# A change to a kernel

A Trainium2 kernel in Tile for eight cores. Each change is traced through the code before it is run; then its result is given, and at the end why.

## The inputs

From the reference program:

~~~python
kernel_name = 'mk_adj_preln_d4_adj_r2_753952'
~~~

The reference program's inputs, by name, type and shape, before any split over the cores:

~~~text
x: bfloat16 [1354, 256]
adj: bfloat16 [1354, 1354]
L0_gnn_Wq: bfloat16 [256, 256]
L0_gnn_bq: bfloat16 [256]
L0_gnn_Wk: bfloat16 [256, 256]
L0_gnn_bk: bfloat16 [256]
L0_gnn_Wv: bfloat16 [256, 256]
L0_gnn_bv: bfloat16 [256]
L1_gnn_W_sa: bfloat16 [256, 256]
L1_gnn_a_sa: bfloat16 [1, 512]
L1_gnn_W_gcnb: bfloat16 [256, 256]
L1_gnn_b_gcnb: bfloat16 [256]
L1_gnn_Wa: bfloat16 [1, 512]
L1_gnn_ba: bfloat16 [1]
L1_gnn_Wb: bfloat16 [1, 512]
L1_gnn_bb: bfloat16 [1]
L2_gnn_W: bfloat16 [256, 256]
L2_gnn_b: bfloat16 [256]
L3_gnn_W: bfloat16 [256, 256]
L3_gnn_U: bfloat16 [256, 256]
~~~

## The kernel

This version passes the check below.

~~~python
import numpy as np
import ml_dtypes
import concourse.bass as bass
from concourse import mybir
BF = mybir.dt.bfloat16
F32 = mybir.dt.float32
AF = mybir.ActivationFunctionType
OP = mybir.AluOpType
AX = mybir.AxisListType
N, D, NC = 1354, 256, 8
Q = 170
NT = (96, 74)
WT = (96, 80)
NCH = (6, 5)
C0 = (0, 6)
C = 11
BIG = 1.0e30
BANKS = ((0, 3), (3, 3), (6, 3), (9, 2))
ALL = [list(range(NC))]
def input_shard_spec():
    return {}
def _slot_tables():
    pad = np.zeros((128, 5), np.float32)
    p = np.arange(128)
    r, a = p // 16, p % 16
    for c in range(5):
        l = 96 + 5 * a + c
        pad[(l >= Q) | (r * Q + l >= N), c] = -BIG
    diag = np.full((128, C, Q), 1000.0, np.float32)
    for i in range(Q):
        a_i, c_i = (i // 6, i % 6) if i < 96 else ((i - 96) // 5, 6 + (i - 96) % 5)
        diag[:, c_i, i] = p - a_i
    pid16 = np.repeat(16.0 * np.arange(8, dtype=np.float32), 128)[:, None]
    bf = ml_dtypes.bfloat16
    return pad.astype(bf), diag.astype(bf), pid16.astype(np.float32)
def kernel(tc, ins, outs):
    with tc.manual_schedule():
        _body(tc, ins, outs)
def _body(tc, ins, outs):
    nc = tc.nc
    out = outs[0]
    pe, dve, act, pool, sp = nc.tensor, nc.vector, nc.scalar, nc.gpsimd, nc.sync
    pad_np, diag_np, pid_np = _slot_tables()
    pad_d = nc.inline_tensor(pad_np, name="padtab")
    diag_d = nc.inline_tensor(diag_np, name="diagtab")
    pid_d = nc.inline_tensor(pid_np, name="pidtab")
    pid = sp.partition_id()
    why = "partition_id is 0..7"
    def within(v, lo, hi):
        return nc.s_assert_within(v, lo, hi, skip_runtime_bounds_check_because=why)
    row0 = sp.snap(pid * Q)
    row1 = sp.snap(pid * Q + 96)
    row2 = within(sp.snap(pid * Q + 164 - (pid // 7) * 6), 164, 1348)
    with tc.sbuf_pool(name="sb", bufs=1) as sb, tc.psum_pool(name="ps", bufs=1) as ps:
        def S(shape, dt, name):
            return sb.tile(shape, dt, name=name)
        def bank(name, dt=F32):
            return ps.tile([128, 512 if dt == F32 else 1024], dt, name=name, tag="st", bufs=4)
        def acc(name):
            return ps.tile([128, 512], F32, name=name, tag="acc", bufs=2)
        def small(name, dt=F32):
            return ps.tile([128, 512 if dt == F32 else 1024], dt, name=name, tag="sm", bufs=2)
        xt = S([96, 2, D], BF, "xt")
        sp.dma_start(out=xt[0:96, 0, :], in_=ins["x"][bass.ds(row0, 96), :])
        sp.dma_start(out=xt[0:68, 1, :], in_=ins["x"][bass.ds(row1, 68), :])
        sp.dma_start(out=xt[68:74, 1, :], in_=ins["x"][bass.ds(row2, 6), :])
        W = {}
        def wtile(nm):
            W[nm] = S([128, 2, D], BF, nm + "_s")
        def loadw(nm, eng):
            if nm not in W:
                wtile(nm)
            eng.dma_start(out=W[nm][:], in_=ins[nm][:, :].rearrange("(k p) f -> p k f", p=128))
        def loadr(nm, n, eng):
            W[nm] = S([1, n], BF, nm + "_s")
            src = ins[nm]
            src = src[:].unsqueeze(0) if len(src.shape) == 1 else src[:, :]
            eng.dma_start(out=W[nm][:], in_=src)
        loadw("L0_gnn_Wq", act)
        loadw("L0_gnn_Wk", act)
        warm_src = S([128, 512], BF, "warm_src")
        dve.memset(warm_src[:], 0.0)
        warm_act = S([1, 2], F32, "warm_act")
        act.activation(warm_act[:, 0:1], warm_src[0:1, 0:1], AF.Exp)
        def warm(n, cols=512):
            w = acc("warm")
            for _ in range(n):
                pe.matmul(w[:, 0:cols], warm_src[:, 0:128], warm_src[:, 0:cols], start=True, stop=True)
        loadw("L0_gnn_Wv", act)
        ident = S([128, 128], BF, "ident")
        onesb = S([128, 176], BF, "onesb")
        mhalf = S([128, 2], F32, "mhalf")
        pool.memset(onesb[:], 1.0)
        pool.affine_select(ident[:], onesb[:, 0:128], pattern=[[-1, 128]], compare_op=OP.is_equal,
                           fill=0.0, base=0, channel_multiplier=1)
        pool.memset(mhalf[:], -0.5)
        ident2 = S([128, 128], BF, "ident2")
        dve.tensor_scalar(ident2[:], ident[:], 2.0, None, OP.mult)
        adjn = S([96, 2, NC * Q], BF, "adjn")
        pool.memset(adjn[:, :, N:NC * Q], 0.0)
        adj = ins["adj"]
        sp.dma_start(out=adjn[0:96, 0, 0:N], in_=adj[bass.ds(row0, 96), :])
        sp.dma_start(out=adjn[0:68, 1, 0:N], in_=adj[bass.ds(row1, 68), :])
        sp.dma_start(out=adjn[68:74, 1, 0:N], in_=adj[bass.ds(row2, 6), :])
        loadr("L0_gnn_bq", D, sp)
        padc = S([128, 5], BF, "padc")
        sp.dma_start(out=padc[:], in_=pad_d[:, :])
        loadw("L1_gnn_W_sa", sp)
        loadr("L1_gnn_a_sa", 512, sp)
        loadr("L0_gnn_bv", D, sp)
        loadr("L1_gnn_Wa", 512, sp)
        loadr("L1_gnn_Wb", 512, sp)
        loadr("L1_gnn_ba", 1, sp)
        loadr("L1_gnn_bb", 1, sp)
        pid16 = S([128, 1], F32, "pid16")
        sp.dma_start(out=pid16[:], in_=pid_d[bass.ds(sp.snap(pid * 128), 128), :])
        hn = [S([96, 2, D], BF, f"hn{i}") for i in range(4)]
        yn = S([96, 2, D], BF, "yn")
        ht = {i: S([128, 2, 176], BF, f"ht{i}") for i in (0, 1, 3)}
        gh = [[S([128, NCH[t], D], BF, f"gh{i}{t}") for t in range(2)] for i in range(4)]
        gt0 = [S([128, 2, NC, WT[t]], BF, f"gta{t}") for t in range(2)]
        gt3 = [S([128, 2, NC, WT[t]], BF, f"gtd{t}") for t in range(2)]
        go = [S([NT[t], NC, D], BF, f"go{t}") for t in range(2)]
        gs = [S([66, NC, WT[t]], BF, f"gs{t}") for t in range(2)]
        srow = S([65, 2, 176], BF, "srow")
        mrow = S([66, Q], BF, "mrow")
        wlr = S([128, 2, 2, 65], BF, "wlr")
        adjb = [S([96, 2, NC, WT[t]], BF, f"adjb{t}") for t in range(2)]
        pool.memset(ht[0][:, :, Q:176], 0.0)
        for t in range(2):
            pool.memset(adjb[1][:, t, :, 74:80], 0.0)
        pool.memset(hn[0][64:96, 1, :], 0.0)
        warm(6)
        shared = [g[:] for gg in gh for g in gg] + [g[:] for g in gt0 + gt3 + go] + [g[64:66] for g in gs]
        with tc.collective(replica_groups=ALL, sems=16, shared_outs=shared) as cc:
            sem = list(cc.sems)
            nsem = [0]
            def send(dst, src, pattern, acquire, **sizes):
                s = sem[nsem[0]]
                nsem[0] += 1
                kw = {"sizes": sizes} if sizes else {}
                inc = cc.remote_dma_broadcast_einops(dst, src, remote_sem=s, repeat=pattern, **kw)
                return (s, inc, acquire)
            def arrive(*tokens):
                for s, inc, acquire in tokens:
                    cc.wait_inc(s, inc, acquire=acquire)
            def send_rows(g, h, t):
                w = WT[t]
                return send(g[t][:], h[0:w, t, :], "R (a c) f -> S (R a) c f", [g[t][:]], a=16, c=NCH[t])
            def send_t(g, h, t):
                return send(g[t][:], h[:, :, t * 96:t * 96 + WT[t]], "R p k f -> S p k R f", [g[t][:]])
            def key_t(g, k, c):
                t = 0 if c < 6 else 1
                return g[t][:, k].rearrange("p r f -> p (r f)")[:, c - C0[t]::NCH[t]]
            def key_n(g, c):
                t = 0 if c < 6 else 1
                return g[t][:, c - C0[t]]
            def layernorm(i, src, pre, post, mid=None):
                st, mv, ve, rs, xc = [], [], [], [], []
                for t in range(2):
                    st.append(S([96, 6], F32, f"st{i}{t}"))
                    mv.append(S([96, 2], F32, f"mv{i}{t}"))
                    ve.append(S([96, 1], F32, f"ve{i}{t}"))
                    rs.append(S([96, 1], F32, f"rs{i}{t}"))
                    xc.append(S([96, D], F32, f"xc{i}{t}"))
                def stats(t):
                    dve.bn_stats(st[t][0:NT[t]], src[0:NT[t], t, :])
                def rstd(t):
                    n = NT[t]
                    dve.bn_aggr(mv[t][0:n], st[t][0:n])
                    dve.tensor_scalar(ve[t][0:n], mv[t][0:n, 1:2], 1e-5, None, OP.add)
                    pool.tensor_tensor(rs[t][0:n], ve[t][0:n], mhalf[0:n, 0:1], OP.pow)
                def center(t):
                    n = NT[t]
                    dve.tensor_scalar(xc[t][0:n], src[0:n, t, :], mv[t][0:n, 0:1], 0.0, OP.subtract, OP.max)
                pre(0)
                stats(0)
                rstd(0)
                pre(1)
                center(0)
                stats(1)
                act.mul(hn[i][0:96, 0, :], xc[0][:], rs[0][:])
                send0 = post(0)
                rstd(1)
                if send0:
                    send0()
                center(1)
                if mid:
                    mid()
                dve.tensor_scalar(hn[i][0:74, 1, :], xc[1][0:74], rs[1][0:74], None, OP.mult)
                send1 = post(1)
                if send1:
                    send1()
            def transpose_own(i, t, eng):
                n = NT[t]
                pt = small(f"pt{i}{t}", BF)
                v = pt[:, 0:192].rearrange("p (k f) -> p k f", k=2)
                for k in range(2):
                    pe.transpose(v[:, k, 0:n], hn[i][0:n, t, k * 128:k * 128 + 128], ident[0:n, 0:n])
                dst = ht[i][:, :, t * 96:t * 96 + n]
                if eng is act:
                    act.copy(dst, v[:, :, 0:n])
                else:
                    dve.tensor_copy(dst, v[:, :, 0:n])
            def col_of(row_ap, n, p, off):
                for j in range(n):
                    pe.matmul(p[:, off + j:off + j + 1], row_ap[:, j * 128:(j + 1) * 128], onesb[0:1, 0:1],
                              start=True, stop=True, skip_group_check=True)
            def transpose_w(w, dst, tag):
                p = small(tag, BF)
                v = p[:, 0:512].rearrange("p (k f) -> p k f", k=2)
                for dk in range(2):
                    for ek in range(2):
                        pe.transpose(v[:, dk, ek * 128:ek * 128 + 128], w[:, ek, dk * 128:dk * 128 + 128], ident[:])
                act.copy(dst[:], v)
            def matw(lw, rw, dst, scale, tag):
                p = acc(tag)
                v = p[:].rearrange("p (k f) -> p k f", k=2)
                for dk in range(2):
                    for ek in range(2):
                        pe.matmul(v[:, dk, :], lw[:, ek, dk * 128:dk * 128 + 128], rw[:, ek, :],
                                  start=(dk == 0 and ek == 0), stop=(dk == 1 and ek == 1), skip_group_check=True)
                act.mul(dst[:], v, scale)
            def queries(m, hT, tag, bias=None):
                p = acc(tag)
                v = p[:, 0:2 * Q].rearrange("p (k f) -> p k f", k=2)
                for mk in range(2):
                    for k in range(2):
                        pe.matmul(v[:, mk, :], m[:, k, mk * 128:mk * 128 + 128], hT[:, k, 0:Q],
                                  start=(mk == 0 and k == 0), stop=(mk == 1 and k == 1), skip_group_check=True)
                g = S([128, 2, Q], BF, tag + "s")
                if bias is not None:
                    for mk in range(2):
                        dve.tensor_scalar(g[:, mk, :], v[:, mk, :], bias[:, mk:mk + 1], None, OP.add)
                else:
                    dve.tensor_copy(g[:], v)
                return g
            Wq, Wk = W["L0_gnn_Wq"], W["L0_gnn_Wk"]
            m0 = S([128, 2, D], BF, "m0")
            matw(Wq, Wk, m0, 1.0 / 16.0, "m0p")
            wvT = S([128, 2, D], BF, "wvT")
            bqc = S([128, 2], BF, "bqc")
            c0 = S([128, 2], F32, "c0")
            e_t0, e_h1, e_h2, e_t3 = [], [], [], []
            adjt = S([128, C, Q], BF, "adjt")
            def adj_blocks(t):
                n = NT[t]
                v = adjn[0:n, t, :].rearrange("p (r f) -> p r f", r=NC)
                dve.tensor_copy(adjb[0][0:n, t], v[:, :, 0:96])
                dve.tensor_copy(adjb[1][0:n, t, :, 0:74], v[:, :, 96:Q])
            def post0(t):
                transpose_own(0, t, act)
                warm(2)
                return lambda: e_t0.append(send_t(gt0, ht[0], t))
            transpose_w(W["L0_gnn_Wv"], wvT, "wvp")
            warm(2)
            layernorm(0, xt, lambda t: None, post0, lambda: adj_blocks(0))
            adj_blocks(1)
            e_h0 = [send_rows(gh[0], hn[0], t) for t in range(2)]
            bqp = small("bqp")
            col_of(W["L0_gnn_bq"], 2, bqp, 0)
            act.copy(bqc[:], bqp[:, 0:2])
            warm(1)
            c0p = small("c0p")
            for m in range(2):
                for k in range(2):
                    pe.matmul(c0p[:, m:m + 1], Wk[:, k, m * 128:m * 128 + 128], bqc[:, k:k + 1],
                              start=(m == 0 and k == 0), stop=(m == 1 and k == 1), skip_group_check=True)
            act.mul(c0[:], c0p[:, 0:2], 1.0 / 16.0)
            late = ("L1_gnn_W_gcnb", "L2_gnn_W", "L3_gnn_W", "L3_gnn_U")
            for nm in late:
                wtile(nm)
                pool.memset(W[nm][:, 0, 0:1], 0.0)
            adjc = S([128, 11, 176], BF, "adjc")
            pool.memset(adjc[:, :, 0:6], 0.0)
            pool.memset(adjc[:, :, 170:176], 1.0)
            pool.memset(adjc[:, 10, :], 0.0)
            diagt = S([128, C, Q], BF, "diagt")
            pool.memset(diagt[:, 0, 0:1], 0.0)
            loadw("L1_gnn_W_gcnb", sp)
            loadr("L1_gnn_b_gcnb", D, sp)
            loadr("L2_gnn_b", D, sp)
            sp.dma_start(out=diagt[:], in_=diag_d[:, :, :])
            o7 = sp.snap((pid // 7) * 6)
            dst0 = within(sp.snap(6 - o7), 0, 6)
            colv = adj[:, bass.ds(within(sp.snap(row0 - o7), 0, 1184), Q)]
            sp.dma_start(out=adjc[:, 0:10, bass.ds(dst0, Q)],
                         in_=colv[0:1280, :].rearrange("(c p) i -> p c i", p=128))
            sp.dma_start(out=adjc[0:74, 10, bass.ds(dst0, Q)], in_=colv[1280:1354, :])
            for nm in late[1:]:
                loadw(nm, sp)
            for i in range(1, 4):
                pool.memset(hn[i][64:96, 1, :], 0.0)
            pool.memset(yn[64:96, 1, :], 0.0)
            pool.memset(ht[3][:, :, Q:176], 0.0)
            for t in range(2):
                pool.memset(gs[t][0:64], 0.0)
                pool.memset(gs[t][0:1], 1.0)
                pool.memset(gs[t][32:33], 1.0)
            pool.memset(srow[64:65], 0.0)
            pool.memset(mrow[:], 0.0)
            pool.memset(mrow[64:66, :], 1.0)
            pool.memset(wlr[:], 0.0)
            g0 = queries(m0, ht[0], "g0", c0)
            for grp, (c_, nch) in enumerate(BANKS):
                pt = bank(f"adjp{grp}", BF)
                for j in range(nch):
                    kt = 0 if c_ + j < 6 else 1
                    for t in range(2):
                        n = NT[t]
                        src = adjb[kt][0:n, t].rearrange("p r f -> p (r f)")[:, c_ + j - C0[kt]::NCH[kt]]
                        pe.transpose(pt[:, j * Q + t * 96:j * Q + t * 96 + n], src, ident[0:n, 0:n])
                d = adjt[:, c_:c_ + nch, :]
                s = pt[:, 0:nch * Q].rearrange("p (c f) -> p c f", f=Q)
                if grp % 2 == 0:
                    act.copy(d, s)
                else:
                    dve.tensor_copy(d, s)
            def prefill(tag, lhs, rhs, pads):
                banks = []
                for b, (c_, nch) in enumerate(BANKS):
                    st = bank(f"{tag}{b}")
                    banks.append(st)
                    padded = pads and b >= 2
                    if padded:
                        pe.matmul(st[:, 0:nch * Q], ident[:], padc[:, c_ - 6:c_ - 6 + nch].unsqueeze(2).to_broadcast([128, nch, Q]),
                                  start=True, stop=False, skip_group_check=True)
                    pe.matmul(st[:, 0:nch * Q], lhs[:], rhs[:, c_:c_ + nch, :],
                              start=not padded, stop=False, skip_group_check=True)
                return banks
            def scores(i, banks, g, gt):
                pm = S([128, 4, Q], BF, f"pm{i}")
                pmc = S([128, Q], BF, f"pmc{i}")
                for b, (c_, nch) in enumerate(BANKS):
                    st = banks[b]
                    for j in range(nch):
                        for k in range(2):
                            pe.matmul(st[:, j * Q:(j + 1) * Q], key_t(gt, k, c_ + j), g[:, k, :],
                                      start=False, stop=(j == nch - 1 and k == 1), skip_group_check=True)
                    dve.tensor_reduce(pm[:, b, :], st[:, 0:nch * Q].rearrange("p (c f) -> p f c", f=Q), AX.X, OP.max)
                    if b == 1:
                        dve.tensor_tensor(pmc[:], pm[:, 0, :], pm[:, 1, :], OP.max)
                    if b >= 2:
                        dve.tensor_tensor(pmc[:], pmc[:], pm[:, b, :], OP.max)
                return pmc
            def neg_max(i, pmc):
                pt = small(f"pmt{i}", BF)
                v = pt[0:96, 0:256].rearrange("p (t f) -> p t f", t=2)
                nm = S([96, 2], BF, f"nm{i}")
                for t in range(2):
                    n = NT[t]
                    pe.transpose(v[0:n, t, :], pmc[:, t * 96:t * 96 + n], ident[:])
                for t in range(2):
                    n = NT[t]
                    dve.tensor_reduce(nm[0:n, t:t + 1], v[0:n, t, :], AX.X, OP.max, negate=True)
                return nm
            def exps(i, banks, nm):
                et = S([128, C, Q], BF, f"et{i}")
                for b, (c_, nch) in enumerate(BANKS):
                    w = banks[b][:, 0:nch * Q].rearrange("p (c f) -> p c f", f=Q)
                    for t in range(2):
                        n = NT[t]
                        pe.matmul(w[:, :, t * 96:t * 96 + n], nm[0:n, t:t + 1].to_broadcast([n, 128]),
                                  ident[0:n, 0:n].unsqueeze(1).to_broadcast([n, nch, n]),
                                  start=False, stop=(t == 1), skip_group_check=True)
                    act.activation(et[:, c_:c_ + nch, :], w, AF.Exp)
                return et
            def rowsum_into(p, et, chunks):
                for c in chunks:
                    for t in range(2):
                        n = NT[t]
                        pe.matmul(p[0:n, t:t + 1], et[:, c, t * 96:t * 96 + n], onesb[:, 0:1],
                                  start=(c == 0 and t == 0), stop=(c == C - 1), skip_group_check=True)
            def gather_t(g, et, p, chunks):
                for c in chunks:
                    for k in range(2):
                        pe.matmul(p[k][:, 0:Q], key_n(g, c)[:, k * 128:k * 128 + 128], et[:, c, :],
                                  start=(c == 0), stop=(c == C - 1), skip_group_check=True)
            def evac(p, name):
                u = S([128, 2, Q], BF, name)
                act.copy(u[:, 0, :], p[0][:, 0:Q])
                dve.tensor_copy(u[:, 1, :], p[1][:, 0:Q])
                return u
            def project(u, w, tag, t, bias=None):
                p = acc(tag)
                n = NT[t]
                if bias is not None:
                    pe.matmul(p[0:n, 0:D], onesb[0:1, 0:n], bias[:, :], start=True, stop=False, skip_group_check=True)
                for k in range(2):
                    pe.matmul(p[0:n, 0:D], u[:, k, t * 96:t * 96 + n], w[:, k, :],
                              start=(bias is None and k == 0), stop=(k == 1), skip_group_check=True)
                return p
            bvp = small("bvp")
            pe.matmul(bvp[0:96, 0:D], onesb[0:1, 0:96], W["L0_gnn_bv"][:, :], start=True, stop=True)
            xb = S([96, 2, D], F32, "xb")
            for t in range(2):
                dve.tensor_tensor(xb[0:NT[t], t, :], bvp[0:NT[t], 0:D], xt[0:NT[t], t, :], OP.add)
            sb0 = prefill("s0b", ident2, adjt, True)
            arrive(*e_t0)
            pmc0 = scores(0, sb0, g0, gt0)
            wsT = S([128, 2, D], BF, "wsT")
            transpose_w(W["L1_gnn_W_sa"], wsT, "wsp")
            cols_p = small("colsp")
            col_of(W["L1_gnn_a_sa"], 4, cols_p, 0)
            col_of(W["L1_gnn_Wa"], 4, cols_p, 4)
            col_of(W["L1_gnn_Wb"], 4, cols_p, 8)
            wcol = S([128, 3, 4], BF, "wcol")
            act.copy(wcol[:], cols_p[:, 0:12].rearrange("p (w j) -> p w j", w=3))
            warm(4)
            nm0 = neg_max(0, pmc0)
            x1 = S([96, 2, D], F32, "x1")
            rd0 = S([96, 2], F32, "rd0")
            et0 = exps(0, sb0, nm0)
            m1 = S([128, C, Q], BF, "m1")
            dve.tensor_scalar(m1[:], adjt[:], 0.0, BIG, OP.is_equal, OP.mult)
            at = S([128, C, Q], BF, "at")
            dve.tensor_scalar(at[:], adjt[:], 0.0, None, OP.not_equal)
            wlr_p = small("wlrp")
            for lr in range(2):
                for m in range(2):
                    for k in range(2):
                        pe.matmul(wlr_p[:, lr * 2 + m:lr * 2 + m + 1], wsT[:, k, m * 128:m * 128 + 128],
                                  wcol[:, 0, lr * 2 + k:lr * 2 + k + 1], start=(k == 0), stop=(k == 1), skip_group_check=True)
            whl = S([128, 2, 4], BF, "whl")
            dve.tensor_copy(whl[:, 0, :], wlr_p[:, 0:4])
            dve.tensor_tensor(whl[:, 1, :], wlr_p[:, 0:4], whl[:, 0, :], OP.subtract)
            dve.tensor_copy(wlr[:, :, :, 0], whl[:, :, 0:2])
            dve.tensor_copy(wlr[:, :, :, 32], whl[:, :, 0:2])
            dve.tensor_copy(wlr[:, :, :, 64], whl[:, :, 2:4])
            gb_r = S([1, 2], BF, "gb_r")
            dve.tensor_copy(gb_r[:, 0:1], W["L1_gnn_ba"][:])
            dve.tensor_copy(gb_r[:, 1:2], W["L1_gnn_bb"][:])
            wg = S([128, 4, 2], BF, "wg")
            dve.tensor_copy(wg[:], wcol[:, 1:3, :].rearrange("p w j -> p j w"))
            ac = S([128, 11, 176], BF, "ac")
            dve.tensor_scalar(ac[:], adjc[:], 0.0, None, OP.not_equal)
            arrive(*e_h0)
            u_p = [acc("u0p0"), acc("u0p1")]
            den0 = small("den0")
            for c_, nch in BANKS:
                gather_t(gh[0], et0, u_p, range(c_, c_ + nch))
                rowsum_into(den0, et0, range(c_, c_ + nch))
            for t in range(2):
                dve.reciprocal(rd0[0:NT[t], t:t + 1], den0[0:NT[t], t:t + 1])
            u0 = evac(u_p, "u0s")
            o0 = [project(u0, wvT, f"o0{t}", t) for t in range(2)]
            def pre1(t):
                n = NT[t]
                dve.scalar_tensor_tensor(x1[0:n, t, :], o0[t][0:n, 0:D], rd0[0:n, t:t + 1], xb[0:n, t, :], OP.mult, OP.add)
            def post1(t):
                e_h1.append(send_rows(gh[1], hn[1], t))
                transpose_own(1, t, act)
            rsum = small("rsum")
            rowsum_into(rsum, at, range(C))
            rsum_s = S([96, 2], F32, "rsum_s")
            for t in range(2):
                act.copy(rsum_s[0:NT[t], t:t + 1], rsum[0:NT[t], t:t + 1])
            vb = prefill("vb", ident, m1, False)
            warm(3)
            layernorm(1, x1, pre1, post1)
            slr_p = small("slrp")
            for hl in range(2):
                for k in range(2):
                    pe.matmul(slr_p[0:65, 0:Q], wlr[:, hl, k, :], ht[1][:, k, 0:Q],
                              start=(hl == 0 and k == 0), stop=(hl == 1 and k == 1))
            dve.tensor_copy(srow[64:65, 0, 0:Q], slr_p[64:65, 0:Q])
            dve.tensor_tensor(srow[64:65, 1, 0:Q], slr_p[64:65, 0:Q], srow[64:65, 0, 0:Q], OP.subtract)
            e_s = [send(gs[t][64:66], srow[64:65, :, t * 96:t * 96 + WT[t]], "R p h f -> S (p h) R f", [gs[t][64:66]])
                   for t in range(2)]
            dve.tensor_copy(mrow[0:33, :], slr_p[0:33, 0:Q])
            dve.tensor_tensor(mrow[32:33, :], slr_p[32:33, 0:Q], mrow[32:33, :], OP.subtract)
            x1h = S([96, 2, D], F32, "x1h")
            for t in range(2):
                n = NT[t]
                pool.tensor_scalar(x1h[0:n, t, :], x1[0:n, t, :], 0.5, None, OP.add)
            s3 = S([128, C, Q], BF, "s3")
            def s3_bank(b):
                c_, nch = BANKS[b]
                dve.scalar_tensor_tensor(s3[:, c_:c_ + nch, :], diagt[:, c_:c_ + nch, :], pid16[:, 0:1],
                                         adjt[:, c_:c_ + nch, :], OP.is_equal, OP.add)
            s3_bank(0)
            s3_bank(1)
            tt_p = [acc("ttp0"), acc("ttp1")]
            arrive(e_h1[0])
            gather_t(gh[1], adjt, tt_p, range(0, 6))
            arrive(e_h1[1])
            gather_t(gh[1], adjt, tt_p, range(6, C))
            tt = S([128, 2, Q], BF, "tts")
            act.copy(tt[:, 0, :], tt_p[0][:, 0:Q])
            act.copy(tt[:, 1, :], tt_p[1][:, 0:Q])
            arrive(e_s[0], e_s[1])
            ea = S([128, C, Q], F32, "ea")
            eb = S([128, C, Q], F32, "eb")
            et1 = S([128, C, Q], BF, "et1")
            vv = [None] * 4
            for b in (2, 0, 1, 3):
                c_, nch = BANKS[b]
                st = vb[b]
                for j in range(nch):
                    kt = 0 if c_ + j < 6 else 1
                    gsv = gs[kt][:].rearrange("k r f -> k (r f)")
                    pe.matmul(st[:, j * Q:(j + 1) * Q], gsv[:, c_ + j - C0[kt]::NCH[kt]], mrow[:],
                              start=False, stop=(j == nch - 1), skip_group_check=True)
                vv[b] = st[:, 0:nch * Q].rearrange("p (c f) -> p c f", f=Q)
            def span(x, b):
                c_, nch = BANKS[b]
                return x[:, c_:c_ + nch, :]
            def lmul(b, eng):
                if eng is act:
                    act.mul(span(ea, b), vv[b], 0.01)
                else:
                    dve.tensor_scalar(span(ea, b), vv[b], 0.01, None, OP.mult)
            def lmax(b):
                dve.tensor_tensor(span(eb, b), vv[b], span(ea, b), OP.max)
            def lexp(b):
                act.activation(span(et1, b), span(eb, b), AF.Exp, scale=-1.0)
            gate_p = small("gatep")
            for t in range(2):
                n = NT[t]
                o = gate_p[0:n, t * 2:t * 2 + 2]
                pe.matmul(o, onesb[0:1, 0:n], gb_r[:], start=(t == 0), stop=False, skip_group_check=True)
                for k in range(2):
                    pe.matmul(o, ht[1][:, k, t * 96:t * 96 + n], wg[:, 2 + k, :], start=False, stop=False, skip_group_check=True)
                for k in range(2):
                    pe.matmul(o, tt[:, k, t * 96:t * 96 + n], wg[:, k, :], start=False, stop=(k == 1), skip_group_check=True)
            yb = S([96, 2, D], F32, "yb")
            pb = small("pb")
            first = True
            for t in range(2):
                n = NT[t]
                pe.matmul(pb[0:n, t * D:t * D + D], onesb[0:1, 0:n], W["L1_gnn_b_gcnb"][:, :], start=first, stop=False, skip_group_check=True)
                first = False
                for k in range(2):
                    pe.matmul(pb[0:n, t * D:t * D + D], tt[:, k, t * 96:t * 96 + n], W["L1_gnn_W_gcnb"][:, k, :],
                              start=False, stop=(k == 1), skip_group_check=True)
            lmul(2, dve)
            lmul(0, act)
            lmul(1, act)
            lmul(3, act)
            lmax(0)
            lexp(0)
            lmax(1)
            lexp(1)
            lmax(2)
            lexp(2)
            lmax(3)
            lexp(3)
            gth = S([96, 4], F32, "gth")
            for t in range(2):
                n = NT[t]
                act.activation(gth[0:n, 2 * t:2 * t + 2], gate_p[0:n, 2 * t:2 * t + 2], AF.Tanh, scale=0.5)
                dve.tensor_scalar(gth[0:n, 2 * t:2 * t + 2], gth[0:n, 2 * t:2 * t + 2], 0.5, 0.5, OP.mult, OP.add)
            for t in range(2):
                n = NT[t]
                dve.tensor_scalar(yb[0:n, t, :], pb[0:n, t * D:t * D + D], gth[0:n, 2 * t + 1:2 * t + 2], None, OP.mult)
            u_p = [acc("u1p0"), acc("u1p1")]
            den1 = bank("den1")
            gather_t(gh[1], et1, u_p, range(0, 3))
            rowsum_into(den1, et1, range(0, 3))
            gather_t(gh[1], et1, u_p, range(3, 6))
            rowsum_into(den1, et1, range(3, 6))
            gather_t(gh[1], et1, u_p, range(6, 9))
            rowsum_into(den1, et1, range(6, 9))
            rowsum_into(den1, et1, range(9, C))
            gather_t(gh[1], et1, u_p, range(9, C))
            ca = S([96, 2], F32, "ca")
            for t in range(2):
                n = NT[t]
                dve.tensor_scalar(ca[0:n, t:t + 1], den1[0:n, t:t + 1], 1e-5, None, OP.add)
            for t in range(2):
                n = NT[t]
                dve.reciprocal(ca[0:n, t:t + 1], ca[0:n, t:t + 1])
            for t in range(2):
                n = NT[t]
                dve.tensor_tensor(ca[0:n, t:t + 1], ca[0:n, t:t + 1], gth[0:n, 2 * t:2 * t + 1], OP.mult)
            u1 = evac(u_p, "u1s")
            y1 = S([96, 2, D], F32, "y1")
            th = S([96, 2, D], F32, "th")
            x2 = S([96, 2, D], F32, "x2")
            pa = [project(u1, W["L1_gnn_W_sa"], f"pa{t}", t) for t in range(2)]
            for t in range(2):
                n = NT[t]
                dve.scalar_tensor_tensor(y1[0:n, t, :], pa[t][0:n, 0:D], ca[0:n, t:t + 1], yb[0:n, t, :], OP.mult, OP.add)
                act.activation(th[0:n, t, :], y1[0:n, t, :], AF.Tanh, scale=0.5)
            def pre2(t):
                n = NT[t]
                dve.scalar_tensor_tensor(x2[0:n, t, :], th[0:n, t, :], 0.5, x1h[0:n, t, :], OP.mult, OP.add)
            def post2(t):
                e_h2.append(send_rows(gh[2], hn[2], t))
            deg_p = bank("degp")
            for c in range(11):
                for t in range(2):
                    n = NT[t]
                    pe.matmul(deg_p[0:n, t:t + 1], ac[:, c, 6 + t * 96:6 + t * 96 + n], onesb[:, 0:1],
                              start=(c == 0 and t == 0), stop=(c == 10), skip_group_check=True)
            b2p = bank("b2p")
            pe.matmul(b2p[0:96, 0:D], onesb[0:1, 0:96], W["L2_gnn_b"][:, :], start=True, stop=True)
            w3T = S([128, 2, D], BF, "w3T")
            transpose_w(W["L3_gnn_W"], w3T, "w3p")
            warm(3)
            layernorm(2, x2, pre2, post2)
            rdeg = S([96, 2], F32, "rdeg")
            rb = S([96, 2], F32, "rb")
            for t in range(2):
                dve.reciprocal(rdeg[0:NT[t], t:t + 1], deg_p[0:NT[t], t:t + 1])
            for t in range(2):
                n = NT[t]
                dve.tensor_tensor(rb[0:n, t:t + 1], rsum_s[0:n, t:t + 1], rdeg[0:n, t:t + 1], OP.mult)
            x2b = S([96, 2, D], F32, "x2b")
            for t in range(2):
                n = NT[t]
                dve.scalar_tensor_tensor(x2b[0:n, t, :], b2p[0:n, 0:D], rb[0:n, t:t + 1], x2[0:n, t, :], OP.mult, OP.add)
            s3_bank(2)
            s3_bank(3)
            nb3 = S([128, C, Q], BF, "nb3")
            dve.tensor_scalar(nb3[:], s3[:], 0.0, -BIG, OP.is_le, OP.mult)
            t1T = S([128, 2, D], BF, "t1T")
            matw(W["L3_gnn_U"], w3T, t1T, 1.0, "t1p")
            m3 = S([128, 2, D], BF, "m3")
            matw(t1T, w3T, m3, 1.0, "m3p")
            warm(3)
            u2_p = [acc("u2p0"), acc("u2p1")]
            arrive(e_h2[0])
            gather_t(gh[2], at, u2_p, range(0, 6))
            arrive(e_h2[1])
            gather_t(gh[2], at, u2_p, range(6, C))
            u2 = evac(u2_p, "u2s")
            o2 = [project(u2, W["L2_gnn_W"], f"o2{t}", t) for t in range(2)]
            x3 = S([96, 2, D], F32, "x3")
            def pre3(t):
                n = NT[t]
                dve.scalar_tensor_tensor(x3[0:n, t, :], o2[t][0:n, 0:D], rdeg[0:n, t:t + 1], x2b[0:n, t, :], OP.mult, OP.add)
            def post3(t):
                transpose_own(3, t, act)
                if t == 0:
                    warm(3)
                return lambda: e_t3.append(send_t(gt3, ht[3], t))
            sb3 = prefill("s3b", ident, nb3, False)
            warm(4)
            layernorm(3, x3, pre3, post3)
            e_h3 = [send_rows(gh[3], hn[3], t) for t in range(2)]
            warm(2)
            g3 = queries(m3, ht[3], "g3")
            warm(2)
            arrive(*e_t3)
            pmc3 = scores(3, sb3, g3, gt3)
            warm(5)
            nm3 = neg_max(3, pmc3)
            et3 = exps(3, sb3, nm3)
            es3 = S([128, C, Q], BF, "es3")
            for b in range(4):
                dve.tensor_tensor(span(es3, b), span(et3, b), span(s3, b), OP.mult)
            den3 = small("den3")
            arrive(*e_h3)
            u_p = [acc("u3p0"), acc("u3p1")]
            for b, (c_, nch) in enumerate(BANKS):
                rowsum_into(den3, et3, range(c_, c_ + nch))
                gather_t(gh[3], es3, u_p, range(c_, c_ + nch))
            rd3 = S([96, 2], F32, "rd3")
            for t in range(2):
                n = NT[t]
                dve.reciprocal(rd3[0:n, t:t + 1], den3[0:n, t:t + 1])
            u3 = evac(u_p, "u3s")
            o3 = [project(u3, W["L3_gnn_W"], f"o3{t}", t) for t in range(2)]
            e_y = []
            for t in range(2):
                n = NT[t]
                dve.scalar_tensor_tensor(yn[0:n, t, :], o3[t][0:n, 0:D], rd3[0:n, t:t + 1], x3[0:n, t, :], OP.mult, OP.add)
                e_y.append(send(go[t][:], yn[0:n, t, :], "R p f -> S p R f", [go[t][:]]))
            lo, hi = 0, 96
            for t in range(2):
                arrive(e_y[t])
                sp.dma_start(out=out[0:1190, :].rearrange("(r l) f -> l r f", l=Q)[lo:hi], in_=go[t][:, 0:7, :])
                last = 96 if t == 0 else 68
                act.dma_start(out=out[1190 + lo:1190 + lo + last, :], in_=go[t][0:last, 7, :])
                lo, hi = 96, Q
~~~

## The check

Each version is built for the chip and then run in the instruction-level simulator with its race detector on. The run must end, and the outputs must be finite and agree with the reference within bounds. A version can fail by a data race, a semaphore race, a deadlock, NaN or inf, wrong values, a read of memory that it has not written, or a refusal by the build. The simulator fills memory that was never written with NaN and refuses most reads of bytes that still belong to an earlier tile. Tile gives a tile its slot at its first write; tiles of one tag take their slots in the order in which the code first writes them, while other ready work may be reordered; a deadlock over slots is found when the kernel is built.

## Change 1, to the kernel above

~~~diff
--- before.py
+++ after.py
@@ -94,6 +94,8 @@
         pool.affine_select(ident[:], onesb[:, 0:128], pattern=[[-1, 128]], compare_op=OP.is_equal,
                            fill=0.0, base=0, channel_multiplier=1)
         pool.memset(mhalf[:], -0.5)
+        onesf = S([1, 1], F32, "onesf")
+        pool.memset(onesf[:], 1.0)
         ident2 = S([128, 128], BF, "ident2")
         dve.tensor_scalar(ident2[:], ident[:], 2.0, None, OP.mult)
         adjn = S([96, 2, NC * Q], BF, "adjn")
@@ -214,7 +216,7 @@
                         pe.transpose(v[:, dk, ek * 128:ek * 128 + 128], w[:, ek, dk * 128:dk * 128 + 128], ident[:])
                 act.copy(dst[:], v)
             def matw(lw, rw, dst, scale, tag):
-                p = acc(tag)
+                p = bank(tag)
                 v = p[:].rearrange("p (k f) -> p k f", k=2)
                 for dk in range(2):
                     for ek in range(2):
@@ -222,18 +224,18 @@
                                   start=(dk == 0 and ek == 0), stop=(dk == 1 and ek == 1), skip_group_check=True)
                 act.mul(dst[:], v, scale)
             def queries(m, hT, tag, bias=None):
-                p = acc(tag)
-                v = p[:, 0:2 * Q].rearrange("p (k f) -> p k f", k=2)
+                p = [acc(f"{tag}{mk}") for mk in range(2)]
+                g = S([128, 2, Q], BF, tag + "s")
                 for mk in range(2):
                     for k in range(2):
-                        pe.matmul(v[:, mk, :], m[:, k, mk * 128:mk * 128 + 128], hT[:, k, 0:Q],
-                                  start=(mk == 0 and k == 0), stop=(mk == 1 and k == 1), skip_group_check=True)
-                g = S([128, 2, Q], BF, tag + "s")
-                if bias is not None:
-                    for mk in range(2):
-                        dve.tensor_scalar(g[:, mk, :], v[:, mk, :], bias[:, mk:mk + 1], None, OP.add)
-                else:
-                    dve.tensor_copy(g[:], v)
+                        pe.matmul(p[mk][:, 0:Q], m[:, k, mk * 128:mk * 128 + 128], hT[:, k, 0:Q],
+                                  start=(k == 0), stop=(k == 1), skip_group_check=True)
+                    if bias is not None:
+                        dve.tensor_scalar(g[:, mk, :], p[mk][:, 0:Q], bias[:, mk:mk + 1], None, OP.add)
+                    elif mk == 0:
+                        act.copy(g[:, mk, :], p[mk][:, 0:Q])
+                    else:
+                        dve.tensor_copy(g[:, mk, :], p[mk][:, 0:Q])
                 return g
             Wq, Wk = W["L0_gnn_Wq"], W["L0_gnn_Wk"]
             m0 = S([128, 2, D], BF, "m0")
@@ -248,25 +250,50 @@
                 v = adjn[0:n, t, :].rearrange("p (r f) -> p r f", r=NC)
                 dve.tensor_copy(adjb[0][0:n, t], v[:, :, 0:96])
                 dve.tensor_copy(adjb[1][0:n, t, :, 0:74], v[:, :, 96:Q])
+            adjp = [bank(f"adjp{b}", BF) for b in range(4)]
+            def adj_tr(b, t):
+                c_, nch = BANKS[b]
+                n = NT[t]
+                for j in range(nch):
+                    kt = 0 if c_ + j < 6 else 1
+                    src = adjb[kt][0:n, t].rearrange("p r f -> p (r f)")[:, c_ + j - C0[kt]::NCH[kt]]
+                    pe.transpose(adjp[b][:, j * Q + t * 96:j * Q + t * 96 + n], src, ident[0:n, 0:n])
+            def adj_evac(b, eng):
+                c_, nch = BANKS[b]
+                d = adjt[:, c_:c_ + nch, :]
+                s = adjp[b][:, 0:nch * Q].rearrange("p (c f) -> p c f", f=Q)
+                if eng is act:
+                    act.copy(d, s)
+                else:
+                    dve.tensor_copy(d, s)
+            bqp = small("bqp")
             def post0(t):
                 transpose_own(0, t, act)
-                warm(2)
+                if t == 1:
+                    col_of(W["L0_gnn_bq"], 2, bqp, 0)
+                    act.copy(bqc[:], bqp[:, 0:2])
+                    adj_tr(2, 0)
+                    adj_tr(3, 0)
                 return lambda: e_t0.append(send_t(gt0, ht[0], t))
             transpose_w(W["L0_gnn_Wv"], wvT, "wvp")
             warm(2)
-            layernorm(0, xt, lambda t: None, post0, lambda: adj_blocks(0))
+            def mid0():
+                adj_blocks(0)
+                adj_tr(0, 0)
+                adj_tr(1, 0)
+            layernorm(0, xt, lambda t: None, post0, mid0)
             adj_blocks(1)
             e_h0 = [send_rows(gh[0], hn[0], t) for t in range(2)]
-            bqp = small("bqp")
-            col_of(W["L0_gnn_bq"], 2, bqp, 0)
-            act.copy(bqc[:], bqp[:, 0:2])
-            warm(1)
             c0p = small("c0p")
             for m in range(2):
                 for k in range(2):
                     pe.matmul(c0p[:, m:m + 1], Wk[:, k, m * 128:m * 128 + 128], bqc[:, k:k + 1],
                               start=(m == 0 and k == 0), stop=(m == 1 and k == 1), skip_group_check=True)
             act.mul(c0[:], c0p[:, 0:2], 1.0 / 16.0)
+            g0 = queries(m0, ht[0], "g0", c0)
+            for b in range(4):
+                adj_tr(b, 1)
+                adj_evac(b, act if b % 2 else dve)
             late = ("L1_gnn_W_gcnb", "L2_gnn_W", "L3_gnn_W", "L3_gnn_U")
             for nm in late:
                 wtile(nm)
@@ -301,21 +328,6 @@
             pool.memset(mrow[:], 0.0)
             pool.memset(mrow[64:66, :], 1.0)
             pool.memset(wlr[:], 0.0)
-            g0 = queries(m0, ht[0], "g0", c0)
-            for grp, (c_, nch) in enumerate(BANKS):
-                pt = bank(f"adjp{grp}", BF)
-                for j in range(nch):
-                    kt = 0 if c_ + j < 6 else 1
-                    for t in range(2):
-                        n = NT[t]
-                        src = adjb[kt][0:n, t].rearrange("p r f -> p (r f)")[:, c_ + j - C0[kt]::NCH[kt]]
-                        pe.transpose(pt[:, j * Q + t * 96:j * Q + t * 96 + n], src, ident[0:n, 0:n])
-                d = adjt[:, c_:c_ + nch, :]
-                s = pt[:, 0:nch * Q].rearrange("p (c f) -> p c f", f=Q)
-                if grp % 2 == 0:
-                    act.copy(d, s)
-                else:
-                    dve.tensor_copy(d, s)
             def prefill(tag, lhs, rhs, pads):
                 banks = []
                 for b, (c_, nch) in enumerate(BANKS):
@@ -331,17 +343,26 @@
             def scores(i, banks, g, gt):
                 pm = S([128, 4, Q], BF, f"pm{i}")
                 pmc = S([128, Q], BF, f"pmc{i}")
-                for b, (c_, nch) in enumerate(BANKS):
-                    st = banks[b]
+                sc = S([128, 3, Q], BF, f"sc{i}")
+                def dots(b):
+                    c_, nch = BANKS[b]
                     for j in range(nch):
                         for k in range(2):
-                            pe.matmul(st[:, j * Q:(j + 1) * Q], key_t(gt, k, c_ + j), g[:, k, :],
+                            pe.matmul(banks[b][:, j * Q:(j + 1) * Q], key_t(gt, k, c_ + j), g[:, k, :],
                                       start=False, stop=(j == nch - 1 and k == 1), skip_group_check=True)
-                    dve.tensor_reduce(pm[:, b, :], st[:, 0:nch * Q].rearrange("p (c f) -> p f c", f=Q), AX.X, OP.max)
-                    if b == 1:
-                        dve.tensor_tensor(pmc[:], pm[:, 0, :], pm[:, 1, :], OP.max)
-                    if b >= 2:
-                        dve.tensor_tensor(pmc[:], pmc[:], pm[:, b, :], OP.max)
+                    return banks[b][:, 0:nch * Q]
+                def top(b, v):
+                    dve.tensor_reduce(pm[:, b, :], v.rearrange("p (c f) -> p f c", f=Q), AX.X, OP.max)
+                top(0, dots(0))
+                top(1, dots(1))
+                act.copy(sc[:], dots(2).rearrange("p (c f) -> p c f", f=Q))
+                v3 = dots(3)
+                dve.tensor_tensor(pmc[:], pm[:, 0, :], pm[:, 1, :], OP.max)
+                top(3, v3)
+                dve.tensor_tensor(pm[:, 2, :], sc[:, 0, :], sc[:, 1, :], OP.max)
+                dve.tensor_tensor(pmc[:], pmc[:], pm[:, 3, :], OP.max)
+                dve.tensor_tensor(pm[:, 2, :], pm[:, 2, :], sc[:, 2, :], OP.max)
+                dve.tensor_tensor(pmc[:], pmc[:], pm[:, 2, :], OP.max)
                 return pmc
             def neg_max(i, pmc):
                 pt = small(f"pmt{i}", BF)
@@ -406,7 +427,14 @@
             col_of(W["L1_gnn_Wb"], 4, cols_p, 8)
             wcol = S([128, 3, 4], BF, "wcol")
             act.copy(wcol[:], cols_p[:, 0:12].rearrange("p (w j) -> p w j", w=3))
-            warm(4)
+            warm(2)
+            wlr_p = small("wlrp")
+            for lr in range(2):
+                for m in range(2):
+                    for k in range(2):
+                        pe.matmul(wlr_p[:, lr * 2 + m:lr * 2 + m + 1], wsT[:, k, m * 128:m * 128 + 128],
+                                  wcol[:, 0, lr * 2 + k:lr * 2 + k + 1], start=(k == 0), stop=(k == 1), skip_group_check=True)
+            warm(2)
             nm0 = neg_max(0, pmc0)
             x1 = S([96, 2, D], F32, "x1")
             rd0 = S([96, 2], F32, "rd0")
@@ -415,12 +443,6 @@
             dve.tensor_scalar(m1[:], adjt[:], 0.0, BIG, OP.is_equal, OP.mult)
             at = S([128, C, Q], BF, "at")
             dve.tensor_scalar(at[:], adjt[:], 0.0, None, OP.not_equal)
-            wlr_p = small("wlrp")
-            for lr in range(2):
-                for m in range(2):
-                    for k in range(2):
-                        pe.matmul(wlr_p[:, lr * 2 + m:lr * 2 + m + 1], wsT[:, k, m * 128:m * 128 + 128],
-                                  wcol[:, 0, lr * 2 + k:lr * 2 + k + 1], start=(k == 0), stop=(k == 1), skip_group_check=True)
             whl = S([128, 2, 4], BF, "whl")
             dve.tensor_copy(whl[:, 0, :], wlr_p[:, 0:4])
             dve.tensor_tensor(whl[:, 1, :], wlr_p[:, 0:4], whl[:, 0, :], OP.subtract)
@@ -437,12 +459,13 @@
             arrive(*e_h0)
             u_p = [acc("u0p0"), acc("u0p1")]
             den0 = small("den0")
-            for c_, nch in BANKS:
-                gather_t(gh[0], et0, u_p, range(c_, c_ + nch))
-                rowsum_into(den0, et0, range(c_, c_ + nch))
+            gather_t(gh[0], et0, u_p, range(0, 3))
+            rowsum_into(den0, et0, range(0, 3))
+            gather_t(gh[0], et0, u_p, range(3, C))
+            rowsum_into(den0, et0, range(3, C))
+            u0 = evac(u_p, "u0s")
             for t in range(2):
                 dve.reciprocal(rd0[0:NT[t], t:t + 1], den0[0:NT[t], t:t + 1])
-            u0 = evac(u_p, "u0s")
             o0 = [project(u0, wvT, f"o0{t}", t) for t in range(2)]
             def pre1(t):
                 n = NT[t]
@@ -450,14 +473,22 @@
             def post1(t):
                 e_h1.append(send_rows(gh[1], hn[1], t))
                 transpose_own(1, t, act)
-            rsum = small("rsum")
-            rowsum_into(rsum, at, range(C))
-            rsum_s = S([96, 2], F32, "rsum_s")
-            for t in range(2):
-                act.copy(rsum_s[0:NT[t], t:t + 1], rsum[0:NT[t], t:t + 1])
+            cnt_p = small("cntp")
+            for c in range(C):
+                pe.matmul(cnt_p[0:1, 0:Q], onesb[:, 0:1], at[:, c, :], start=(c == 0), stop=(c == C - 1), skip_group_check=True)
+            cnt = S([1, 2, 176], F32, "cnt")
+            pool.memset(cnt[:], 1.0)
             vb = prefill("vb", ident, m1, False)
             warm(3)
             layernorm(1, x1, pre1, post1)
+            act.copy(cnt[0:1, 0, 0:Q], cnt_p[0:1, 0:Q])
+            s3 = S([128, C, Q], BF, "s3")
+            def s3_bank(b):
+                c_, nch = BANKS[b]
+                dve.scalar_tensor_tensor(s3[:, c_:c_ + nch, :], diagt[:, c_:c_ + nch, :], pid16[:, 0:1],
+                                         adjt[:, c_:c_ + nch, :], OP.is_equal, OP.add)
+            s3_bank(0)
+            s3_bank(1)
             slr_p = small("slrp")
             for hl in range(2):
                 for k in range(2):
@@ -473,13 +504,6 @@
             for t in range(2):
                 n = NT[t]
                 pool.tensor_scalar(x1h[0:n, t, :], x1[0:n, t, :], 0.5, None, OP.add)
-            s3 = S([128, C, Q], BF, "s3")
-            def s3_bank(b):
-                c_, nch = BANKS[b]
-                dve.scalar_tensor_tensor(s3[:, c_:c_ + nch, :], diagt[:, c_:c_ + nch, :], pid16[:, 0:1],
-                                         adjt[:, c_:c_ + nch, :], OP.is_equal, OP.add)
-            s3_bank(0)
-            s3_bank(1)
             tt_p = [acc("ttp0"), acc("ttp1")]
             arrive(e_h1[0])
             gather_t(gh[1], adjt, tt_p, range(0, 6))
@@ -537,19 +561,21 @@
             lmul(0, act)
             lmul(1, act)
             lmul(3, act)
+            gth = S([96, 4], F32, "gth")
+            for t in range(2):
+                n = NT[t]
+                act.activation(gth[0:n, 2 * t:2 * t + 2], gate_p[0:n, 2 * t:2 * t + 2], AF.Tanh, scale=0.5)
             lmax(0)
             lexp(0)
             lmax(1)
+            for t in range(2):
+                n = NT[t]
+                dve.tensor_scalar(gth[0:n, 2 * t:2 * t + 2], gth[0:n, 2 * t:2 * t + 2], 0.5, 0.5, OP.mult, OP.add)
             lexp(1)
             lmax(2)
             lexp(2)
             lmax(3)
             lexp(3)
-            gth = S([96, 4], F32, "gth")
-            for t in range(2):
-                n = NT[t]
-                act.activation(gth[0:n, 2 * t:2 * t + 2], gate_p[0:n, 2 * t:2 * t + 2], AF.Tanh, scale=0.5)
-                dve.tensor_scalar(gth[0:n, 2 * t:2 * t + 2], gth[0:n, 2 * t:2 * t + 2], 0.5, 0.5, OP.mult, OP.add)
             for t in range(2):
                 n = NT[t]
                 dve.tensor_scalar(yb[0:n, t, :], pb[0:n, t * D:t * D + D], gth[0:n, 2 * t + 1:2 * t + 2], None, OP.mult)
@@ -559,10 +585,13 @@
             rowsum_into(den1, et1, range(0, 3))
             gather_t(gh[1], et1, u_p, range(3, 6))
             rowsum_into(den1, et1, range(3, 6))
-            gather_t(gh[1], et1, u_p, range(6, 9))
-            rowsum_into(den1, et1, range(6, 9))
-            rowsum_into(den1, et1, range(9, C))
-            gather_t(gh[1], et1, u_p, range(9, C))
+            gather_t(gh[1], et1, u_p, range(6, C))
+            rowsum_into(den1, et1, range(6, C))
+            yb = S([96, 2, D], F32, "yb")
+            for t in range(2):
+                n = NT[t]
+                dve.tensor_scalar(yb[0:n, t, :], pb[0:n, t * D:t * D + D], gth[0:n, 2 * t + 1:2 * t + 2], None, OP.mult)
+            u1 = evac(u_p, "u1s")
             ca = S([96, 2], F32, "ca")
             for t in range(2):
                 n = NT[t]
@@ -573,7 +602,6 @@
             for t in range(2):
                 n = NT[t]
                 dve.tensor_tensor(ca[0:n, t:t + 1], ca[0:n, t:t + 1], gth[0:n, 2 * t:2 * t + 1], OP.mult)
-            u1 = evac(u_p, "u1s")
             y1 = S([96, 2, D], F32, "y1")
             th = S([96, 2, D], F32, "th")
             x2 = S([96, 2, D], F32, "x2")
@@ -589,23 +617,27 @@
                 e_h2.append(send_rows(gh[2], hn[2], t))
             deg_p = bank("degp")
             for c in range(11):
-                for t in range(2):
-                    n = NT[t]
-                    pe.matmul(deg_p[0:n, t:t + 1], ac[:, c, 6 + t * 96:6 + t * 96 + n], onesb[:, 0:1],
-                              start=(c == 0 and t == 0), stop=(c == 10), skip_group_check=True)
+                pe.matmul(deg_p[0:1, 0:Q], onesb[:, 0:1], ac[:, c, 6:176], start=(c == 0), stop=(c == 10), skip_group_check=True)
+            act.copy(cnt[0:1, 1, 0:Q], deg_p[0:1, 0:Q])
             b2p = bank("b2p")
             pe.matmul(b2p[0:96, 0:D], onesb[0:1, 0:96], W["L2_gnn_b"][:, :], start=True, stop=True)
             w3T = S([128, 2, D], BF, "w3T")
             transpose_w(W["L3_gnn_W"], w3T, "w3p")
+            cnt4_p = small("cnt4p")
+            for q in range(2):
+                for t in range(2):
+                    n = NT[t]
+                    pe.matmul(cnt4_p[0:n, q * 2 + t:q * 2 + t + 1], cnt[0:1, q, t * 96:t * 96 + n], onesf[:],
+                              start=True, stop=True, skip_group_check=True)
             warm(3)
             layernorm(2, x2, pre2, post2)
             rdeg = S([96, 2], F32, "rdeg")
             rb = S([96, 2], F32, "rb")
             for t in range(2):
-                dve.reciprocal(rdeg[0:NT[t], t:t + 1], deg_p[0:NT[t], t:t + 1])
-            for t in range(2):
-                n = NT[t]
-                dve.tensor_tensor(rb[0:n, t:t + 1], rsum_s[0:n, t:t + 1], rdeg[0:n, t:t + 1], OP.mult)
+                dve.reciprocal(rdeg[0:NT[t], t:t + 1], cnt4_p[0:NT[t], 2 + t:3 + t])
+            for t in range(2):
+                n = NT[t]
+                dve.tensor_tensor(rb[0:n, t:t + 1], cnt4_p[0:n, t:t + 1], rdeg[0:n, t:t + 1], OP.mult)
             x2b = S([96, 2, D], F32, "x2b")
             for t in range(2):
                 n = NT[t]
@@ -639,9 +671,7 @@
             warm(4)
             layernorm(3, x3, pre3, post3)
             e_h3 = [send_rows(gh[3], hn[3], t) for t in range(2)]
-            warm(2)
             g3 = queries(m3, ht[3], "g3")
-            warm(2)
             arrive(*e_t3)
             pmc3 = scores(3, sb3, g3, gt3)
             warm(5)
@@ -653,14 +683,14 @@
             den3 = small("den3")
             arrive(*e_h3)
             u_p = [acc("u3p0"), acc("u3p1")]
-            for b, (c_, nch) in enumerate(BANKS):
-                rowsum_into(den3, et3, range(c_, c_ + nch))
-                gather_t(gh[3], es3, u_p, range(c_, c_ + nch))
+            rowsum_into(den3, et3, range(0, 3))
+            gather_t(gh[3], es3, u_p, range(0, C))
+            rowsum_into(den3, et3, range(3, C))
+            u3 = evac(u_p, "u3s")
             rd3 = S([96, 2], F32, "rd3")
             for t in range(2):
                 n = NT[t]
                 dve.reciprocal(rd3[0:n, t:t + 1], den3[0:n, t:t + 1])
-            u3 = evac(u_p, "u3s")
             o3 = [project(u3, W["L3_gnn_W"], f"o3{t}", t) for t in range(2)]
             e_y = []
             for t in range(2):
~~~

### Trace

1. The diff, hunk by hunk.
- `onesf` [1,1] F32 is added and memset on Pool.
- `matw` takes its PSUM tile from tag "st" (4 slots), not "acc" (2).
- `queries` uses two "acc" tiles, one per `mk`, with copies split over ACT and DVE.
- `adj_tr`/`adj_evac` replace the adjacency loop. `adjp` is four "st" tiles, `mid0` issues transposes, `post0(1)` takes the `bqp` work, and `g0` moves up.
- `scores`: bank 2 is copied by ACT to `sc`, and the maxima are regrouped.
- `wlr_p` moves before `neg_max`.
- `u0`/`den0` are reordered.
- `rsum` becomes `cnt_p`, a [1,170] row copied to `cnt` after `layernorm(1)`; `s3` moves up.
- `gth` moves up; a second `yb` tile and loop appear; `u1` is evacuated earlier.
- `deg_p` becomes a row, and `cnt4_p` turns both rows into columns.
- Two `warm(2)` calls go; layer 3 is reordered.

2. "st" slots. First writes in order: m0p, adjp0-3, s0b0-3, vb0-3, den1, degp, b2p, t1p, m3p, s3b0-3. Rotating gives m0p 0, adjp 1,2,3,0, s0b 1,2,3,0, vb 1,2,3,0, den1 1, degp 2, b2p 3, t1p 0, m3p 1, s3b 2,3,0,1. Does any tile wait for a reader that sits behind it? adjp3 waits for `act.mul(dst[:], v, scale)` of m0, issued earlier. s0b waits for `adj_evac`, issued earlier. t1p waits for vb3, read by `lmul(3, act)` and `lmax(3)`, earlier. s3b1 waits for b2p, read by the `x2b` ops, also earlier. No cycle.

3. Adjacency transposes. `mid0` runs `adj_blocks(0)` then `adj_tr(0, 0)` and `adj_tr(1, 0)`: chunks 0-5, from `adjb[0][0:96, 0]`, just written. `adj_tr(2, 0)` and `(3, 0)` in `post0(1)` read `adjb[1][0:96, 0]`; its columns 74:80 come from the early Pool memset. After `adj_blocks(1)` come `adj_tr(b, 1)` with n = 74, then the copy. Columns written for bank 0: 0..95, 170..265, 340..435, then 96..169 and so on: all 510. Bank 3 has 340. The Trainium skill (PSUM) says a 2-byte transpose never accumulates, overwrites, and writes slots in pairs forming a word; starts 0, 96, 170, 266 and counts 128, 96, 74 on the free side are even, so each lands at its address. Interleaving four banks cannot disturb a sum. `adjt` exists before the calls.

4. `bqp` and `c0p`. "sm" order: wvp, pt00, pt01, bqp, c0p. The `small("bqp")` call is early, but its slot comes at `col_of` in `post0(1)`, after pt01. bqp needs pt00's slot, freed by its ACT copy. `c0p` needs `bqc`, copied on ACT right after. The bias DMA on SP depends on no compute. `c0` is then ready for `queries(m0, ...)`.

5. `queries`. Each `p[mk]` has its own bank with `start=(k == 0)`, so neither start clears the other's bits. All 2x170 columns of `g` are written. "acc" holds only the two tiles there; warm tiles before them have no readers. In layer 3, o20 and o21 are read in `pre3`, before g3. This holds.

6. `scores`. Bank 2 is (6,3), so `sc[128,3,Q]` fits exactly. `top` runs for 0, 1, 3; `pm[:,2]` is max(sc0, sc1), then max with sc2. `pmc` folds 0, 1, 3, 2. All four are covered, and bf16 rounding is monotone, so the maximum is the same. ACT reads bank 2 while PE fills bank 3, a different bank. `exps` later accumulates with `start=False` as the bits still stand.

7. "sm" around layer 1: wlrp, pmt0, den0, cntp, pt10, pt11, slrp. wlrp is read on DVE after `nm0`, `m1`, `at`, none of which need den0. The harder question: `cnt_p` stays live until `act.copy(cnt[0:1, 0, 0:Q], ...)`, which follows `layernorm(1)`, while pt10 and pt11 pass through a 2-slot tag. Strict rotation would give pt11 cntp's slot, and ACT holds `copy(pt11)` ahead of the `cnt` copy, which would be a cycle.

8. That suspicion depends on how a slot is picked. A slot is given at the first write, from the free ones. At pt11's first write, den0 has been read, and pt10's only reader, the ACT copy in `transpose_own(1, 0, act)`, is already in the order. So one slot is free: pt10's. pt11 can take it, and cntp keeps the other. slrp then comes after the `cnt` copy. No cycle on that reading; the selection code is not printed, so some doubt remains.

9. Counts. `cnt_p[0:1, 0:Q]` sums `at[:, c, :]` over partitions and 11 chunks, the same total as `rowsum_into(rsum, at, ...)` gave, now along a row. `deg_p` uses `ac[:, c, 6:176]`, columns 6+i, as before. `cnt` is filled with 1.0 by Pool, then both 170-wide rows are copied on ACT. `cnt4_p` multiplies fp32 [1,n] by fp32 `onesf` [1,1]: columns 0,1 hold rsum and 2,3 hold deg, and `rdeg` reads `2 + t`, `rb` reads `t`. Counts up to 1354 stay fp32. Each start clears bits, not data, as the Trainium skill (PSUM) states, so earlier columns survive. cnt4p is read on DVE before pt30.

10. `yb` twice. The old loop after `lexp(3)` remains, and a new tile named "yb" is written from `pb` again. If the name is the tag with bufs=1, the second write waits for the first tile's DVE writes, which precede it on DVE. `y1` reads the second `yb`, written on all n rows. `pb` stays live a little longer; cnt4p waits for those DVE reads, which need only pb and gth. The first copy is dead work.

11. The rest. `gth` gets Tanh then 0.5, 0.5 on DVE before any read. `whl` still follows `wlr_p`. den0, den1 and den3 start only at c == 0, t == 0, and chunk 0 comes first. `s3` reads `diagt`, `pid16` and `adjt`, all written earlier. Sends are still 16 in the same order: t0, h0, h1, s, h2, t3, h3, y. New SBUF is a few KiB.

12. Weighing: no certain fault was found. The riskiest access is pt11's first write while `cnt_p` is live, closed by the ACT copy of pt10, which frees a slot beforehand. A build deadlock over that tag is the main residual risk. The forecast is a pass.

Verdict before the run: it passes the check (chance of passing: 72 in 100).

### Result

The version passed the check.

## Why change 1 passed

A near version produced NaN or inf:

~~~text
concourse.bass_interp.WorkerFailure: Worker process crashed during simulation: 1 (exit code 1), 2 (exit code 1), 3 (exit code 1), 4 (exit code 1), 5 (exit code 1), 6 (exit code 1), 7 (exit code 1), 8 (exit code 1)
Worker 1 raised bass_rust.NonfiniteError: adjp1_208 has 36864 nan elements, 56.470588235294116%
(The other workers' errors are in this exception's `raised`, and on stderr.)
~~~

From that version to this one:

~~~diff
--- before.py
+++ after.py
@@ -270,8 +270,5 @@
             def post0(t):
                 transpose_own(0, t, act)
-                if t == 0:
-                    adj_tr(0, 0)
-                    adj_tr(1, 0)
-                else:
+                if t == 1:
                     col_of(W["L0_gnn_bq"], 2, bqp, 0)
                     act.copy(bqc[:], bqp[:, 0:2])
@@ -281,5 +278,9 @@
             transpose_w(W["L0_gnn_Wv"], wvT, "wvp")
             warm(2)
-            layernorm(0, xt, lambda t: None, post0, lambda: adj_blocks(0))
+            def mid0():
+                adj_blocks(0)
+                adj_tr(0, 0)
+                adj_tr(1, 0)
+            layernorm(0, xt, lambda t: None, post0, mid0)
             adj_blocks(1)
             e_h0 = [send_rows(gh[0], hn[0], t) for t in range(2)]
~~~

The place that could most easily break is the first half of the adjacency transposes, which read `adjb` on PE. In `layernorm` the order is `send0 = post(0)`, `rstd(1)`, `send0()`, `center(1)`, `mid()`, then `post(1)`. `adj_blocks(0)` is what writes `adjb[0][0:96, 0]`, and it runs only inside `mid`. In this version `mid0` calls `adj_blocks(0)` first, then `adj_tr(0, 0)` and `adj_tr(1, 0)`. Tile therefore records each transpose as a read after that DVE write.

In the near version `post0(0)` called the same two transposes, ahead of `mid`. A dependency follows the order in which the code is written, so those transposes had no earlier writer to wait for and read unwritten `adjb`, which the simulator fills with NaN.

The message fits. 36864 is 128 x 288, that is three chunks of 96 columns over 128 partitions, and 36864 of 65280 (128 x 510) is 56.47 percent. Those are exactly the t = 0 columns of a three-chunk bank; the t = 1 columns were written from real data after `adj_blocks(1)`. The deciding rule, that a read depends only on writes issued before it, comes from Tile's behaviour as the code uses it; the NaN fill comes from the check.

On a chip. No chip run of this version is shown, and a pass in the simulator leaves that open.

The trace in hindsight. Step 3 decided it: "`mid0` runs `adj_blocks(0)` then `adj_tr(0, 0)` and `adj_tr(1, 0)`" is the order that the near run lacked. Its column counts, 510 and 340, recount correctly. Its list of free-side counts is wrong in one entry: these transposes write 96 or 74 free columns each, and 128 is their partition count, so the evenness that it needs still holds.

Step 2 is right in its count, 1 + 4 + 4 + 4 + 5 + 4 first writes over four slots, and in finding no cycle. Its slot numbers assume strict rotation, the same unprinted choice that step 8 doubts, so the pass does not confirm them.

Step 12 names "pt11's first write while `cnt_p` is live" as the riskiest access; the near version failed elsewhere, at the `adjb` read, which step 3 had already cleared for this version. Step 8 rested on a guess about how a free slot is picked; the pass settles that no deadlock is found over "sm". Step 10 hung on an "If" about the tag of the second `yb`; the pass shows that it builds and gives right values.

Step 11's count of sends, eight pairs, is 16, matching `sems=16`.

To carry over. When transposes are pulled forward into callbacks of a helper, expand the helper's call order and check that the copy filling their source is issued before them; a read written ahead of its producer waits for nothing.
